# A change to a kernel

A Trainium2 kernel in raw Bass. Each change is traced through the code before it is run; then its result is given, and at the end why.

## The inputs

From the reference program:

~~~python
kernel_name = 'mk_gnn_preln_d1_gnn_r8_a41c92'
~~~

The reference program's inputs, by name, type and shape:

~~~text
x: float32 [12500, 64]
src: int32 [200000]
dst: int32 [200000]
edge_type_64: int32 [200000]
edge_weight1: float32 [200000, 1]
L0_gnn_basis: float32 [64, 64, 64]
L0_gnn_comp: float32 [64, 64]
L0_gnn_bias: float32 [64]
L0_gnn_res_w: float32 [64, 64]
L0_gnn_res_b: float32 [64]
L0_gnn_gamma: float32 [64]
L0_gnn_beta: float32 [64]
~~~

## The kernel

This version passes the check below. Parts that the changes do not touch are left out, as marked.

~~~python
import math
from contextlib import ExitStack
import concourse.bass as bass
from concourse import mybir
F32 = mybir.dt.float32
I32 = mybir.dt.int32
BF16 = mybir.dt.bfloat16
ALU = mybir.AluOpType
ACT = mybir.ActivationFunctionType
AX = mybir.AxisListType.X
P = 128
BANK = 512
LN_EPS = 1e-5
BN_EPS = 1e-5
GT = 8
GE = GT * P
CLS = 8
NZB = 4
ZT = 4
NZS = 4
NY = 36
NOH = 20
UT = 4
NAP = 4
LAG = 2
LNT = 14
HEAD = 512
HC = 4
HB = 8
NRING = 8
HEAD_ENDS = (209, 296, 362, 418, 467, HEAD)
HEAD_NODES = (5, 6, 7, 8, 9, 9)
SUM_NODES = 256
HALF = 32
NABS = 8
NHOH = 5
NHP = 3
REL_STEP = 1
WIN_BLOCK = 12
WINS = (36, 40, 46, 50, 54, 60, 64, 68, 72, 76, 82)
WIN = max(WINS)
DONE_GROUP, DONE_NODES, DONE_STEP = 176, 9216, 5
REGS = 32
SP_EVERY, SP_FIRST, NSP = 50, 58, 3
ACT_BATCH, ACT_REST, ACT_EPI, ACT_TILES, NACT = 13, 64, 10, 9, 2
def rgcn_kernel(nc, x, src, dst, etype, weight, basis, comp, bias, res_w, res_b, gamma, beta, out):
    N, F = x.shape
    E = src.shape[0]
    R = comp.shape[0]
    NT = math.ceil(N / P)
    LAST = N - (NT - 1) * P
    NQ = NT // 2
    NCH = math.ceil(NT * P / BANK)
    NCLS = R // CLS
    NG = math.ceil(E / GE)
    LE = E - (NG - 1) * GE
    NTILES = math.ceil(E / P)
    HG = HEAD // GT
    NGZ = NG - HG
    GA, GB = math.ceil(NGZ / 2), NGZ // 2
    EH = HEAD * P
    HR = HEAD // HC
    NHB = HEAD // HB
    NHK = len(HEAD_ENDS)
    NZT = NTILES - HEAD
    NLN = NT // LNT
# ... lines 67 to 69 left out
    NU = GT // UT
    units = [range(u * UT, min((u + 1) * UT, NZT)) for u in range(math.ceil(NZT / UT))]
    seq = [(HEAD + t, u, k, len(tiles)) for u, tiles in enumerate(units) for k, t in enumerate(tiles)]
    assert len(seq) == NZT
    unit_end = [n for n, (_, _, k, size) in enumerate(seq) if k == size - 1]
    act_tile_at = []
    for a in range(ACT_TILES):
        rows = (a + 1) * P
        if rows <= ACT_BATCH * NHB:
            act_tile_at.append(rows * (NZT * 0.82) / (ACT_BATCH * NHB) + 60)
        else:
            act_tile_at.append(NZT * 0.82 + (rows - ACT_BATCH * NHB) * 0.36 + 45)
    owner, queue_at, nsp, nact = {}, 0, 0, 0
    for u, tiles in enumerate(units):
        queue_at += len(tiles)
        if u >= len(units) - NU or u % NU < NU - 1:
            continue
        if nact < ACT_TILES and queue_at >= act_tile_at[nact]:
            owner[unit_end[u]] = ("act", nact)
            nact += 1
        elif queue_at >= SP_FIRST + SP_EVERY * nsp + nsp + nact:
            owner[unit_end[u]] = ("sp", nsp)
            nsp += 1
    assert nact == ACT_TILES
    tiles_of_queue = {q: [t for t in sorted(owner) if owner[t][0] == q] for q in ("sp", "act")}
    pool_tiles = [t for t in range(NZT) if t not in owner]
    pool_nth = {t: q for q, t in enumerate(pool_tiles)}
    def window(u):
        return WINS[u // (WIN_BLOCK * NU)]
    chunk_of = [sum(t >= end for end in HEAD_ENDS) for t in range(HEAD)]
    chunk_from = (0,) + HEAD_ENDS[:-1]
    METAS = ["key", "lo", "hi", ("idx", 0), ("rel", 0), ("wgt", 0), ("idx", 1), ("rel", 1), ("wgt", 1), "hstats", "zstats"]
    METAS_AT = 4
    HKEYS_AT, ZROWS_AT = 2, 3
    EPI = 2 * BANK
    NEPI = math.ceil(NT * P / EPI)
    EPI_EARLY = DONE_NODES // EPI
    epi_width = [min(BANK, NT * P // 2 - n * BANK) for n in range(NEPI)]
    done_unit = (DONE_GROUP - HG) * NU - 1
    epi_after = [unit_end[done_unit] + (n + 1) * DONE_STEP for n in range(EPI_EARLY)]
    assert DONE_NODES % EPI == 0 and epi_after[-1] + NOH + 1 < NZT
    DUMP = NT * P
    ROWS = DUMP + P
    head_items = [("centre", 0), ("spread", 0), ("factor", 0)]
# ... lines 114 to 118 left out
        if t + 1 in HEAD_ENDS:
            n = chunk_of[t]
            head_items += [("relations", n, r) for r in range(0, HALF, REL_STEP)] + [("flush", n)]
    HEAD_FROM, HEAD_UNTIL = 4, unit_end[done_unit] - 2 * NOH
    sums, done = [], 0
    for t in range(NZT):
        sums.append(("tile", t))
        until = len(head_items) * (t + 1 - HEAD_FROM) // (HEAD_UNTIL - HEAD_FROM)
        while done < min(until, len(head_items)):
            sums.append(head_items[done])
            done += 1
    assert done == len(head_items)
    table = nc.dram_tensor("z_table", [NCLS * N * CLS, F], F32)
    accd = nc.dram_tensor("acc_rows", [ROWS, F], F32)
    hd = nc.dram_tensor("head_rows", [NHB, P, HB * F], F32)
    wd = nc.dram_tensor("w_full", [P, HALF * F], F32)
    with ExitStack() as ctx:
        def sb(name, shape, dt=F32):
            return ctx.enter_context(nc.sbuf_tensor(name, shape, dt))
        def sem(name):
            return ctx.enter_context(nc.semaphore(name))
        ARENA = NT * P + SUM_NODES + 16
        NCLEAR, NSC = math.ceil(ARENA / 2048), SUM_NODES * HALF // 2048
        acc = sb("acc", [P, ARENA])
# ... lines 143 to 149 left out
        xp = res[:, :, :].bitcast(BF16).rearrange("p c (a n) -> p c a n", a=2)
# ... lines 151 to 154 left out
        def rest(size):
            free[0] += size
            assert free[0] <= NCH * BANK
            return rflat[:, free[0] - size:free[0]]
# ... lines 159 to 176 left out
        zst = sb("zst", [P, NZS, ZT, BANK])
        zflat = zst[:, :, :, :].rearrange("p s t n -> p (s t n)")
        wcopy = zst[:, NZS - 1, :, :].rearrange("p t n -> p (t n)").rearrange("p (r f) -> p r f", f=F)
        xo = zflat[:, 0:NT * F].rearrange("p (t f) -> p t f", f=F)
        sacc = zflat[:, 0:SUM_NODES * HALF]
        mom = sb("mom", [P, 4, NT])
        idx_all = sb("idx_all", [P, NG * GT], I32)
# ... lines 184 to 194 left out
        off_i = sb("off_i", [1, HEAD], I32)
        chunk_i = sb("chunk_i", [1, NHK], I32)
        chunk_f = sb("chunk_f", [1, NHK])
        over = sb("over", [1, 2 * NHK + NU * len(WINS)])
        hm = sb("hm", [P, 2, 3, HB])
        hw = sb("hw", [P, 2, HB, 2])
        ident = sb("ident", [P, P])
        stack2 = sb("stack2", [P, F])
# ... lines 203 to 209 left out
        cols = sb("cols", [P, 4])
        gstat = sb("gstat", [P, 2, 3, NU])
        base_i = sb("base_i", [1, NGZ * NU], I32)
        flag_f = sb("flag_f", [1, 2])
        flag_i = sb("flag_i", [1, 1], I32)
        bst = sb("bst", [P, NEPI, 6])
        halves = sb("halves", [P, 2])
        bmv = sb("bmv", [P, 10])
        wmean = sb("wmean", [P, P])
        wdiff = sb("wdiff", [P, P])
# ... lines 220 to 226 left out
        zps = ctx.enter_context(nc.psum_tensor("zps", [P, NZB, BANK], F32))
        aps = ctx.enter_context(nc.psum_tensor("aps", [P, 2, BANK], F32))
        mps = ctx.enter_context(nc.psum_tensor("mps", [P, 2, BANK], F32))
# ... lines 230 to 235 left out
        s_cst, s_pc = sem("s_cst"), sem("s_pc")
# ... lines 237 to 240 left out
        s_xo, s_xre = sem("s_xo"), sem("s_xre")
# ... lines 242 to 247 left out
        s_flag = sem("s_flag")
# ... lines 249 to 251 left out
        s_oh, s_agg, s_acc = sem("s_oh"), sem("s_agg"), sem("s_acc")
# ... lines 253 to 261 left out
        s_e1, s_eh, s_ey, s_bst, s_st, s_sc, s_o, s_oc, s_out = (
            sem(n) for n in ("s_e1", "s_eh", "s_ey", "s_bst", "s_st", "s_sc", "s_o", "s_oc", "s_out"))
        s_cols = sem("s_cols")
        AHEAD = 2
# ... lines 266 to 293 left out
        def bank_of(job):
            return zps[:, at[job] % NZB, :]
        NST = NCLS // ZT
        STORES = [(t, h) for t in range(NT) for h in range(NST)]
        zview = table[:, :].rearrange("(n r) f -> n (r f)", r=R)
        def head_due(n):
            return max(0, min(NHB, int((62 + 3.05 * n - 34) / (1.28 * HB))))
        def evac_done_of_store(n):
            return 1 + ZT * (n + 1)
        def table_landed(e):
            for k in range(NZS):
                e.wait_ge(s_zst[k], 16 * len(range(k, len(STORES), NZS)))
        def head_stored(e):
            for k in range(NRING):
                e.wait_ge(s_hst[k], 16 * len(range(k, NHB, NRING)))
        def fast_path_flag(e):
            e.wait_ge(s_flag, 1)
            return e.value_load(flag_i[0:1, 0:1], min_val=0, max_val=1)
        def fetch(e, regs, t, r, to, landed):
            ch, g = divmod(seq[t][1] // NU, GA)
            if r % REGS == 0:
                e.load(regs, last_rows[g:g + 1, ch, r:r + REGS])
            at_row = e.snap(regs[r % REGS], min_val=0, max_val=NCLS * N * CLS - 1)
            e.dma_start(to[r:r + 1, :], table[bass.ds(at_row, 1), :]).then_inc(landed, 16)
        def head_psum(t):
            return (mps[:, 0, :], mps[:, 1, :], zps[:, 0, :])[t % NHP]
        def unit_psum(u):
            return (aps[:, 0, :], aps[:, 1, :], zps[:, 1, :], zps[:, 2, :])[u % NAP]
        def halves_psum(n):
            return (zps[:, 0, :], zps[:, NZB - 1, :], mps[:, 0, :], mps[:, 1, :])[n % NZB]
        block = ctx.enter_context(nc.Block())
        @block.sync
        def _(e):
# ... lines 327 to 342 left out
            def store_head(b):
                e.wait_ge(s_hg[b % NRING], 16 * HB * (b // NRING + 1))
                e.dma_start(hd[b, :, :], ring[:, b % NRING, :, :].rearrange("p i f -> p (i f)")).then_inc(s_hst[b % NRING], 16)
# ... lines 346 to 381 left out
            with e.Else():
# ... lines 383 to 391 left out
                for j, t in enumerate(tiles_of_queue["sp"]):
                    if j >= NSP:
                        e.wait_ge(s_agg, tiles_of_queue["sp"][j - NSP] + 1)
                    for r in range(P):
                        fetch(e, regs, t, r, sp_rows[:, j % NSP, :], s_sp[j % NSP])
                e.wait_ge(s_rel, NHK)
            table_landed(e)
            e.dma_start(xo[:, 0:NT - 1, :], xv).then_inc(s_xre, 16)
            e.dma_start(xo[0:LAST, NT - 1, :], x[(NT - 1) * P:N, :]).then_inc(s_xre, 16)
            ov = out[0:(NT - 1) * P, :].rearrange("(t p) f -> p t f", p=P)
            for n, t0 in enumerate(range(0, NT, 8)):
                t1 = min(t0 + 8, NT - 1)
                e.wait_ge(s_oc, n + 1)
                e.dma_start(ov[:, t0:t1, :], xo[:, t0:t1, :]).then_inc(s_out, 16)
            e.dma_start(out[(NT - 1) * P:N, :], xo[0:LAST, NT - 1, :]).then_inc(s_out, 16)
            e.wait_ge(s_out, 16 * (math.ceil(NT / 8) + 1))
        @block.gpsimd
        def _(e):
            e.memset(ident[:, :], 0.0).then_inc(s_pc, 1)
            e.memset(stack2[:, :], 0.0).then_inc(s_pc, 1)
            e.memset(lower[:, :], 0.0).then_inc(s_pc, 1)
            e.memset(ones[:, :], 1.0)
            e.wait_ge(s_pc, 3)
            e.affine_select(out=ident[:, :], in_=ident[:, :], compare_op=ALU.not_equal, fill=1.0,
                            base=0, pattern=[[-1, P]], channel_multiplier=1).then_inc(s_cst, 1)
            e.affine_select(out=lower[:, :], in_=lower[:, :], compare_op=ALU.is_ge, fill=1.0,
                            base=0, pattern=[[1, P]], channel_multiplier=-1).then_inc(s_cst, 1)
            e.affine_select(out=stack2[:, :], in_=stack2[:, :], compare_op=ALU.not_equal, fill=1.0,
                            base=0, pattern=[[-1, F]], channel_multiplier=1).then_inc(s_pc, 1)
            e.wait_ge(s_pc, 4)
            e.affine_select(out=stack2[:, :], in_=stack2[:, :], compare_op=ALU.not_equal, fill=1.0,
                            base=-F, pattern=[[-1, F]], channel_multiplier=1).then_inc(s_cst, 1)
            e.iota(iota[:, :], [[1, max(HEAD_NODES) * HALF]], base=0, channel_multiplier=0,
                   allow_small_or_imprecise_dtypes=True).then_inc(s_cst, 1)
            e.iota(dumprow[:, :], [[1, 1]], base=DUMP, channel_multiplier=1,
                   allow_small_or_imprecise_dtypes=True).then_inc(s_cst, 1)
            e.wait_ge(s_hidx, 1)
            for t in range(HEAD):
                b, i = divmod(t, HB)
                if i == 0 and b >= NRING:
                    e.wait_ge(s_hst[b % NRING], 16 * (b // NRING))
                e.indirect_dma_start(out=ring[:, b % NRING, i, :], out_offset=None, in_=x,
                                     in_offset=bass.IndirectOffsetOnAxis(ap=idx_all[:, t:t + 1], axis=0)
                                     ).then_inc(s_hg[b % NRING], 16)
            flag = fast_path_flag(e)
            table_landed(e)
            with e.If(flag < 1):
                e.wait_ge(s_g["me"], 1)
                e.wait_ge(s_g["clr"], 16 * math.ceil(ROWS // P * F / 2048))
                with e.Fori(0, NTILES) as t:
                    e.tensor_copy(gidx[:, :], idx_all[:, bass.ds(t, 1)]).then_inc(s_g["idx"], 1)
                    e.wait_ge(s_g["idx"], t + 1)
                    e.sem_inc(s_g["go"], 1)
                    e.indirect_dma_start(out=gy[:, :], out_offset=None, in_=table[:, :],
                                         in_offset=bass.IndirectOffsetOnAxis(ap=gidx[:, :], axis=0)).then_inc(s_g["y"], 16)
                    e.wait_ge(s_g["sum"], t + 1)
                    e.sem_inc(s_g["go"], 1)
                    e.indirect_dma_start(out=accd[:, :], out_offset=bass.IndirectOffsetOnAxis(ap=gsidx[:, :], axis=0),
                                         in_=gsum[:, :], in_offset=None, compute_op=ALU.add).then_inc(s_g["add"], 16)
                    e.wait_ge(s_g["add"], t * 16 + 16)
            with e.Else():
                e.wait_ge(s_me, len(METAS))
                for q, t in enumerate(pool_tiles):
                    col = seq[t][0]
                    if q >= NY:
                        e.wait_ge(s_agg, pool_tiles[q - NY] + 1)
                    e.indirect_dma_start(out=ys[:, q % NY, :], out_offset=None, in_=table[:, :],
                                         in_offset=bass.IndirectOffsetOnAxis(ap=idx_all[:, col:col + 1], axis=0)
                                         ).then_inc(s_y[q % NY], 16)
        @block.scalar
        def _(e):
            def head_rows(arr):
                return arr[0:EH].rearrange("(p n) -> p n", p=HR)
# ... lines 465 to 475 left out
            def take(job, to, frm):
                e.wait_ge(s_pz, at[job] + 1)
                e.activation(to, frm, ACT.Copy).then_inc(s_ez, 1)
            def square(c):
                e.wait_ge(s_xc, c + 1)
                if c >= 2:
                    e.wait_ge(s_var, c - 1)
                e.activation(sq[:, c % 2, :, :], xr[:, c * LNT:(c + 1) * LNT, :], ACT.Square).then_inc(s_sq, 1)
            def deviation(c):
                e.wait_ge(s_var, c + 1)
                e.activation(mom[:, 3, c * LNT:(c + 1) * LNT], mom[:, 2, c * LNT:(c + 1) * LNT], ACT.Sqrt).then_inc(s_dev, 1)
# ... lines 487 to 503 left out
            def second_part(c):
                n = X0 + c
                w = min(BANK, NT * P - c * BANK)
                e.wait_ge(s_rem, n + 1)
                e.activation(xp[F:P, c, 0, 0:w], rem[F:P, n % 2, 0:w], ACT.Copy).then_inc(s_p2, 1)
            def products(c):
                for n in range(c * BANK // P * NST, min((c + 1) * BANK // P, NT) * NST):
                    t, h = STORES[n]
                    rows = LAST if t == NT - 1 else P
                    if n == NZS - 1:
                        e.wait_ge(s_wd, 16)
                    if n >= NZS:
                        e.wait_ge(s_zst[n % NZS], 16 * (n // NZS))
                    for i in range(ZT):
                        job = ("z", h * ZT + i, t)
                        take(job, zst[0:rows, n % NZS, i, :], bank_of(job)[0:rows, :])
# ... lines 520 to 541 left out
            def shifted(n):
                w = epi_width[n]
                e.wait_ge(s_e1, n + 1)
                e.activation(acc[:, n * EPI:n * EPI + w], halves_psum(n)[:, 0:w], ACT.Relu, bias=cols[:, 0:1]).then_inc(s_eh, 1)
            flag = fast_path_flag(e)
            with e.If(flag >= 1):
                def clear(to):
                    w = to.shape[1]
                    return e.activation(to, ones[:, 0:1].broadcast_to([P, w]), ACT.Copy, scale=0.0)
# ... lines 551 to 560 left out
                def fetch_rows(count):
                    for n in range(fetched_rows[0], min(fetched_rows[0] + count, ACT_TILES * P)):
                        a, r = divmod(n, P)
                        if r == 0 and a >= NACT:
                            e.wait_ge(s_agg, tiles_of_queue["act"][a - NACT] + 1)
                        fetch(e, regs, tiles_of_queue["act"][a], r, act_rows[:, a % NACT, :], s_act[a % NACT])
                        fetched_rows[0] = n + 1
# ... lines 568 to 595 left out
                            clear(sacc[:, a:a + 2048]).then_inc(s_flush, 1)
                fetch_rows(ACT_REST)
                for n in range(EPI_EARLY):
                    shifted(n)
                    fetch_rows(ACT_EPI)
                fetch_rows(ACT_TILES * P)
            with e.Else():
                for n in range(EPI_EARLY):
                    shifted(n)
            for n in range(EPI_EARLY, NEPI):
                shifted(n)
            e.wait_ge(s_st, 4)
            e.activation(bmv[:, 4:5], bmv[:, 3:4], ACT.Sqrt).then_inc(s_st, 1)
            e.wait_ge(s_st, 9)
            for n, w in enumerate(epi_width):
                y = acc[:, n * EPI:n * EPI + w]
                e.activation(y, y, ACT.Identity, scale=bmv[:, 6:7], bias=bmv[:, 8:9]).then_inc(s_sc, 1)
        @block.vector
        def _(e):
            steps = {s_dv: 0, s_tail: 0, s_g["fix"]: 0}
            def link(ins, s=s_dv):
                steps[s] += 1
                ins.then_inc(s, 1)
                e.wait_ge(s, steps[s])
# ... lines 620 to 623 left out
            def take_head(to_all):
                return e.tensor_copy(to_all[:, 0:HEAD].rearrange("p (g i) -> p i g", i=HC),
                                     mflat[:, 0:HC * P].rearrange("p (i g) -> p i g", i=HC)[:, :, 0:HR])
            def centre(c):
                t0, t1 = c * LNT, (c + 1) * LNT
                e.wait_ge(s_x[c], 32 if c == NLN - 1 else 16)
                link(e.tensor_reduce(mom[:, 0, t0:t1], xr[:, t0:t1, :], AX, ALU.add))
                link(e.tensor_scalar(mom[:, 1, t0:t1], mom[:, 0, t0:t1], 1.0 / F, None, ALU.mult))
                e.tensor_tensor(xr[:, t0:t1, :], xr[:, t0:t1, :],
                                mom[:, 1, t0:t1].unsqueeze(2).broadcast_to([P, LNT, F]), ALU.subtract).then_inc(s_xc, 1)
            def variance(c):
                t0, t1 = c * LNT, (c + 1) * LNT
                e.wait_ge(s_sq, c + 1)
                link(e.tensor_reduce(mom[:, 2, t0:t1], sq[:, c % 2, :, :], AX, ALU.add))
                e.tensor_scalar(mom[:, 2, t0:t1], mom[:, 2, t0:t1], 1.0 / F, LN_EPS, ALU.mult, ALU.add).then_inc(s_var, 1)
            def scale(c):
                t0, t1 = c * LNT, (c + 1) * LNT
                e.wait_ge(s_dev, c + 1)
                e.reciprocal(mom[:, 3, t0:t1], mom[:, 3, t0:t1]).then_inc(s_ln, 1)
            def duplicate(c):
                t0, t1 = c * BANK // P, min((c + 1) * BANK // P, NT)
                e.wait_ge(s_ln, math.ceil(t1 / LNT))
                if c >= 2:
                    e.wait_ge(s_pz, at["x", c - 2] + 1)
                e.tensor_tensor(xdup[:, c % 2, 0:t1 - t0, :, :],
                                xr[:, t0:t1, :].unsqueeze(2).broadcast_to([P, t1 - t0, 2, F]),
                                mom[:, 3, t0:t1].unsqueeze(2).unsqueeze(3).broadcast_to([P, t1 - t0, 2, F]),
                                ALU.mult).then_inc(s_dup, 1)
            def split(n):
# ... lines 653 to 672 left out
                else:
# ... lines 674 to 679 left out
                    link(e.tensor_copy(x2l[:, 0:w], rem[0:F, n % 2, 0:w]))
                    e.tensor_tensor(xp[0:F, c, 1, 0:w], rem[0:F, n % 2, 0:w], x2l[:, 0:w], ALU.subtract).then_inc(s_xo, 1)
            def stats_of_head():
                e.tensor_copy(base_h.rearrange("p (g i) -> p i g", i=HC),
# ... lines 684 to 695 left out
                e.tensor_copy(chunk_i[:, :], chunk_f[:, :])
                link(e.tensor_copy(off_i[:, :], base_h))
            def stats_of_groups():
                spans = over[:, 2 * NHK:].rearrange("p (h k) -> p h k", h=NU)
                e.tensor_copy(base_i[:, :].rearrange("p (g h) -> p h g", h=NU),
                              mps[0:1, 0, 0:NU * NGZ].rearrange("p (h g) -> p h g", h=NU))
                e.tensor_reduce(spans, mps[0:1, 1, 0:NU * NGZ].rearrange("p (h k g) -> p h k g", h=NU, g=WIN_BLOCK),
                                AX, ALU.max).then_inc(s_me, 1)
                e.wait_ge(s_me, len(METAS))
                e.tensor_reduce(flag_f[:, 0:1], base_i[:, done_unit + 1:NGZ * NU], AX, ALU.min)
                for k, w in enumerate(WINS):
                    last = e.tensor_scalar(spans[:, :, k:k + 1], spans[:, :, k:k + 1], float(w - 1), None, ALU.subtract)
                link(last)
                link(e.tensor_scalar(flag_f[:, 0:1], flag_f[:, 0:1], float(DONE_NODES), None, ALU.is_ge))
                link(e.tensor_reduce(flag_f[:, 1:2], over[:, :], AX, ALU.max))
                e.scalar_tensor_tensor(out=flag_i[:, :], in0=flag_f[:, 1:2], scalar=0.0, in1=flag_f[:, 0:1],
                                       op0=ALU.is_le, op1=ALU.mult).then_inc(s_flag, 1)
            def tiles_of(a):
                return a[0:HR, :].rearrange("p (c n) -> p c n", c=HC)
            def base_of_tiles():
                return hspan[0:HR, 0, :].unsqueeze(2).broadcast_to([HR, HC, P])
            def keys_of_head():
                e.wait_ge(s_hin, 16 * 3)
                e.tensor_reduce(hspan[0:HR, 0, :], tiles_of(hdst_i), AX, ALU.min)
                link(e.tensor_reduce(hspan[0:HR, 1, :], tiles_of(hdst_i), AX, ALU.max))
                link(e.tensor_tensor(hspan[0:HR, 1, :], hspan[0:HR, 1, :], hspan[0:HR, 0, :], ALU.subtract))
                e.tensor_scalar(hmod_i[0:HR, :], hety_i[0:HR, :], HALF - 1, None, ALU.bitwise_and)
                link(e.tensor_tensor(tiles_of(hkey_f), tiles_of(hdst_i), base_of_tiles(), ALU.subtract))
                link(e.scalar_tensor_tensor(out=hkey_f[0:HR, :], in0=hkey_f[0:HR, :], scalar=float(HALF), in1=hmod_i[0:HR, :],
                                            op0=ALU.mult, op1=ALU.add))
                link(e.tensor_scalar(hmask_f[0:HR, :], hety_i[0:HR, :], float(HALF), None, ALU.is_ge))
                link(e.tensor_tensor(hhi_f[0:HR, :], hlo_f[0:HR, :], hmask_f[0:HR, :], ALU.mult))
                e.tensor_tensor(hlo_f[0:HR, :], hlo_f[0:HR, :], hhi_f[0:HR, :], ALU.subtract).then_inc(s_met, 1)
            def rows_of_table(ch, g):
                def parts(a):
                    return a[0:g, ch, :].rearrange("p (h n) -> p h n", h=NU)
# ... lines 732 to 779 left out
            def moments(n):
                w = epi_width[n]
                y = acc[:, n * EPI:n * EPI + w]
                e.wait_ge(s_eh, n + 1)
                e.tensor_tensor(y, y, res[:, n, 0:w], ALU.add).then_inc(s_ey, 1)
                e.wait_ge(s_ey, n + 1)
                if n < NEPI - 1:
                    e.bn_stats(bst[:, n, :], y).then_inc(s_bst, 1)
                else:
                    e.bn_stats(bst[0:F, n, :], y[0:F, :])
                    e.bn_stats(bst[F:P, n, :], y[F:P, 0:w - (P - LAST)]).then_inc(s_bst, 1)
            flag = fast_path_flag(e)
            with e.If(flag < 1):
                e.wait_ge(s_g["ld"], 16 * 11)
                e.memset(wgt_all[E % P:P, NTILES - 1:NTILES], 0.0)
                e.tensor_copy(rel_all[:, 0:NTILES], rel_all[:, 0:NTILES].bitcast(I32))
                link(e.scalar_tensor_tensor(out=idx_all[:, 0:NTILES], in0=idx_all[:, 0:NTILES], scalar=float(R),
                                            in1=acc_i[:, 0:NTILES], op0=ALU.mult, op1=ALU.add), s_g["fix"])
                e.memset(acc[:, :], 0.0).then_inc(s_g["me"], 1)
                table_landed(e)
                e.memset(zflat[:, 0:2048], 0.0).then_inc(s_g["zero"], 1)
                e.wait_ge(s_g["me"], 1)
                with e.Fori(0, NTILES) as t:
                    e.tensor_copy(gdst[:, 0:1], rel_all[:, bass.ds(t, 1)])
                    e.tensor_copy(gdst[:, 1:2], wgt_all[:, bass.ds(t, 1)]).then_inc(s_g["mul"], 1)
                    e.wait_ge(s_g["mul"], t * 4 + 1)
                    e.tensor_scalar(gdstb[:, :], ones[:, :], gdst[:, 0:1], None, ALU.mult).then_inc(s_g["bcast"], 1)
                    e.wait_ge(s_g["row"], t + 1)
                    e.tensor_scalar(geq[:, :], mps[:, 0, 0:P], gdst[:, 0:1], None, ALU.is_equal).then_inc(s_g["mul"], 1)
                    e.tensor_tensor(gnum[:, 1:2], dumprow[:, :], gdst[:, 0:1], ALU.subtract)
                    e.wait_ge(s_g["mul"], t * 4 + 2)
# ... lines 811 to 829 left out
            with e.Else():
# ... lines 831 to 833 left out
                def add_up(u):
                    added[0] += 1
                    if u % GT == 0:
                        e.load(bases, base_i[0:1, u:u + GT])
                    base = e.snap(bases[u % GT], min_val=0, max_val=N - 1)
                    e.wait_ge(s_agg, unit_end[u] + 1)
                    e.wait_ge(s_acc, u + NCLEAR)
                    win = acc[:, bass.ds(base, window(u))]
                    e.tensor_tensor(win, win, unit_psum(u)[:, 0:window(u)], ALU.add).then_inc(s_acc, 1)
                def add_head(t):
                    b, i = divmod(t, HB)
                    w = HEAD_NODES[chunk_of[t]] * HALF
                    off = e.snap(regs[b % 2][i], min_val=0, max_val=SUM_NODES * HALF - w)
                    e.wait_ge(s_hagg, t + 1)
                    e.wait_ge(s_hadd, t)
                    e.wait_ge(s_flush, NSC * (chunk_of[t] + 1))
                    win = sacc[:, bass.ds(off, w)]
                    e.tensor_tensor(win, win, head_psum(t)[:, 0:w], ALU.add).then_inc(s_hadd, 1)
                for kind, t, *_ in sums:
# ... lines 853 to 893 left out
                    elif kind == "flush":
                        base = e.value_load(chunk_i[0:1, t:t + 1], min_val=0, max_val=N - 1)
                        e.wait_ge(s_rel, t + 1)
                        e.wait_ge(s_acc, NCLEAR + added[0])
                        win = acc[0:F, bass.ds(base, SUM_NODES)]
                        e.tensor_tensor(win, win, zps[0:F, NZB - 1, 0:SUM_NODES], ALU.add).then_inc(s_hout, 1)
                        e.wait_ge(s_hout, t + 1)
                for u in range(len(units) - LAG, len(units)):
                    add_up(u)
                e.wait_ge(s_acc, len(units) + NCLEAR)
                e.engine_nop().then_inc(s_sum, 1)
            for n in range(EPI_EARLY, NEPI):
                moments(n)
            upper = (NQ - 1) * P + LAST
            for h, nodes, sign in ((0, N - upper, 1.0), (1, upper, -1.0)):
                for to, factor in ((wmean, nodes / N), (wdiff, sign)):
                    for k in range(2):
                        e.tensor_scalar(to[h * F:(h + 1) * F, k * F:(k + 1) * F], stack2[h * F:(h + 1) * F, :], factor, None, ALU.mult)
            e.wait_ge(s_bst, NEPI)
            e.bn_aggr(halves[:, :], bst[:, :, :].rearrange("p a b -> p (a b)")).then_inc(s_st, 1)
            e.wait_ge(s_st, 2)
            link(e.tensor_copy(bmv[:, 0:3], mps[:, 0, 0:3]))
            link(e.tensor_tensor(bmv[:, 9:10], bmv[:, 2:3], bmv[:, 2:3], ALU.mult))
            e.scalar_tensor_tensor(out=bmv[:, 3:4], in0=bmv[:, 9:10], scalar=(N - upper) * upper / N / N,
                                   in1=bmv[:, 1:2], op0=ALU.mult, op1=ALU.add).then_inc(s_st, 1)
            e.wait_ge(s_st, 3)
            e.tensor_scalar(bmv[:, 3:4], bmv[:, 3:4], BN_EPS, None, ALU.add).then_inc(s_st, 1)
            e.wait_ge(s_st, 5)
            e.wait_ge(s_cols, 16 * 8)
            e.reciprocal(bmv[:, 5:6], bmv[:, 4:5]).then_inc(s_st, 1)
            e.wait_ge(s_st, 6)
            e.tensor_tensor(bmv[:, 6:7], bmv[:, 5:6], cols[:, 2:3], ALU.mult).then_inc(s_st, 1)
            e.wait_ge(s_st, 7)
            e.tensor_tensor(bmv[:, 7:8], bmv[:, 0:1], bmv[:, 6:7], ALU.mult).then_inc(s_st, 1)
            e.wait_ge(s_st, 8)
            e.tensor_tensor(bmv[:, 8:9], cols[:, 3:4], bmv[:, 7:8], ALU.subtract).then_inc(s_st, 1)
            e.wait_ge(s_xre, 32)
            for n, w in enumerate(epi_width):
                t0, k = 8 * n, w // P * 2
                e.wait_ge(s_o, n + 1)
                e.tensor_tensor(xo[:, t0:t0 + k, :], xo[:, t0:t0 + k, :],
                                zps[:, n % NZB, 0:k * F].rearrange("p (t f) -> p t f", f=F), ALU.add).then_inc(s_oc, 1)
        @block.tensor
        def _(e):
            def transpose(to, frm, k):
                return e.matmul(to, lhsT=frm, rhs=ident[0:k, 0:k], is_transpose=True, start=True, stop=True)
            def bank(job):
                if at[job] >= NZB:
                    e.wait_ge(*nth[jobs[at[job] - NZB]])
                return bank_of(job)
            def head_tiles(frm):
                for i in range(HC):
                    last = transpose(mflat[:, i * P:i * P + HR], frm[0:HR, i * P:(i + 1) * P], HR)
                return last
# ... lines 948 to 963 left out
            def transposed_x(c):
                b = bank(("x", c))
                t0, t1 = c * BANK // P, min((c + 1) * BANK // P, NT)
                e.wait_ge(s_dup, c + 1)
                for t in range(t0, t1):
                    last = transpose(b[:, (t - t0) * P:(t - t0 + 1) * P],
                                     xdup[:, c % 2, t - t0, :, :].rearrange("p a f -> p (a f)"), P)
                last.then_inc(s_pz, 1)
            def three_parts(to, stationary, moving):
                for a, (px, pw) in enumerate(((0, 0), (0, 1), (1, 2))):
                    last = e.matmul(to, lhsT=stationary(px, pw), rhs=moving(px, pw), start=(a == 0), stop=(a == 2))
                return last
            def product(c, t):
                b = bank(("z", c, t))
                ch, n0 = divmod(t * P, BANK)
                if c == 0 and n0 == 0:
                    e.wait_ge(s_xo, ch + 1)
                    e.wait_ge(s_p2, X0 + ch + 1)
                three_parts(b, lambda px, pw: xp[:, ch, px, n0:n0 + P],
                            lambda px, pw: wp[:, pw, c * CLS:(c + 1) * CLS, :].rearrange("p r f -> p (r f)")).then_inc(s_pz, 1)
            def residual(c):
                b = bank(("r", c))
                for ch in range(2 * c, min(2 * c + 2, NCH)):
                    tiles = min(BANK, NT * P - ch * BANK) // P
                    for h in range(2):
                        last = three_parts(
                            b[h * F:(h + 1) * F, (ch - 2 * c) * 2 * P:(ch - 2 * c) * 2 * P + tiles // 2 * P],
                            lambda px, pw: wp[:, pw, R, :],
                            lambda px, pw: xp[:, ch, px, 0:tiles * P].rearrange("p (t a n) -> p t a n", a=2, n=P)[:, :, h, :])
                last.then_inc(s_pz, 1)
            def meta(n):
                what = METAS[n]
                if n:
                    e.wait_ge(s_me, n)
                if what == "hstats":
                    for k in range(2):
                        for i in range(HC):
                            last = transpose(mps[0:1, k, i * P:i * P + HR], hspan[0:HR, k, i:i + 1], HR)
                    last.then_inc(s_mt, 1)
                elif what == "zstats":
                    for k, b in ((0, 0), (2, 1)):
                        for h in range(NU):
                            transpose(mps[0:1, b, h * NGZ:h * NGZ + GA], gstat[0:GA, 0, k, h:h + 1], GA)
                            last = transpose(mps[0:1, b, h * NGZ + GA:(h + 1) * NGZ], gstat[0:GB, 1, k, h:h + 1], GB)
                    last.then_inc(s_mt, 1)
                elif n < 3:
                    e.wait_ge(s_met, 1)
                    head_tiles({"key": hkey_f, "lo": hlo_f, "hi": hhi_f}[what]).then_inc(s_mt, 1)
                else:
                    frm, ch = {"idx": idx_f, "rel": rel_f, "wgt": wgt_f}[what[0]], what[1]
                    g = (GA, GB)[ch]
                    e.wait_ge(s_met, ch + 2)
                    for i in range(GT):
                        last = transpose(mflat[:, i * P:i * P + g], frm[0:g, ch, i * P:(i + 1) * P], g)
                    last.then_inc(s_mt, 1)
# ... lines 1019 to 1029 left out
            def sum_halves(n):
                if n == 0:
                    e.wait_ge(s_ez, emptied[s_ez])
                    e.wait_ge(s_me, len(METAS))
                if n >= NZB:
                    e.wait_ge(s_eh, n - NZB + 1)
                w = epi_width[n]
                both = acc[:, n * EPI:n * EPI + 2 * w].rearrange("p (t a n) -> p t a n", a=2, n=P)
                for h in range(2):
                    last = e.matmul(halves_psum(n)[h * F:(h + 1) * F, 0:w], lhsT=stack2[:, :], rhs=both[:, :, h, :],
                                    start=True, stop=True)
                last.then_inc(s_e1, 1)
            flag = fast_path_flag(e)
            with e.If(flag < 1):
# ... lines 1044 to 1050 left out
                for q in range(NQ):
                    if q >= 2:
                        e.wait_ge(s_g["back"], 16 + q - 1)
                    transpose(aps[:, q % 2, 0:P], xo[:, 2 * q:2 * q + 2, :].rearrange("p t f -> p (t f)"), P).then_inc(s_g["tp"], 1)
                e.wait_ge(s_sum, 1)
                for n in range(EPI_EARLY):
                    sum_halves(n)
            with e.Else():
                by_relation = sacc.rearrange("p (n r) -> p r n", r=HALF)
                e.wait_ge(s_ez, emptied[s_ez])
                for kind, t, *r in sums:
                    if kind == "tile":
# ... lines 1063 to 1073 left out
                        else:
                            j = owner[t][1]
                            e.wait_ge(s_act[j % NACT], 16 * P * (j // NACT + 1))
                            rows = act_rows[:, j % NACT, :]
                        e.wait_ge(s_oh, t + 1)
                        h, w = (k % 2) * F, window(u)
                        e.matmul(unit_psum(u)[h:h + F, 0:w], lhsT=rows, rhs=oh[:, t % NOH, 0:w],
                                 start=(k < 2), stop=(k >= size - 2)).then_inc(s_agg, 1)
                        if t in epi_after:
                            if t == epi_after[0]:
                                e.wait_ge(s_acc, done_unit + 1 + NCLEAR)
                                e.wait_ge(s_hout, NHK)
                            sum_halves(epi_after.index(t))
                    elif kind == "head":
                        w = HEAD_NODES[chunk_of[t]] * HALF
                        e.wait_ge(s_hab, t + 1)
# ... lines 1090 to 1118 left out
_INS = ["x", "src", "dst", "edge_type_64", "edge_weight1", "L0_gnn_basis", "L0_gnn_comp", "L0_gnn_bias",
        "L0_gnn_res_w", "L0_gnn_res_b", "L0_gnn_gamma", "L0_gnn_beta"]
def kernel(**inputs):
# ... lines 1122 to 1126 left out
    for name in _INS:
# ... lines 1128 to 1131 left out
        args.append(nc.dram_tensor(f"in_{name}", a.shape, mybir.dt.from_np(a.dtype), kind="ExternalInput").ap())
    shape = inputs["x"].shape
    args.append(nc.dram_tensor("out_x", shape, F32, kind="ExternalOutput").ap())
# ... lines 1135 to 1138 left out
~~~

## The check

Each version is built for the chip and then run in the instruction-level simulator with its race detector on. The run must end, and the outputs must be finite and agree with the reference within bounds. A version can fail by a data race, a semaphore race, a deadlock, NaN or inf, wrong values, a read of memory that it has not written, or a refusal by the build. The simulator fills memory that was never written with NaN and refuses most reads of bytes that still belong to an earlier tile.

## Change 1, to the kernel above

~~~diff
--- before.py
+++ after.py
@@ -39,10 +39,10 @@
 WIN_BLOCK = 12
 WINS = (36, 40, 46, 50, 54, 60, 64, 68, 72, 76, 82)
 WIN = max(WINS)
-DONE_GROUP, DONE_NODES, DONE_STEP = 176, 9216, 5
+DONE, DONE_STEP = ((176, 9), (187, 11)), 5
 REGS = 32
 SP_EVERY, SP_FIRST, NSP = 50, 58, 3
-ACT_BATCH, ACT_REST, ACT_EPI, ACT_TILES, NACT = 13, 64, 10, 9, 2
+ACT_BATCH, ACT_REST, ACT_EPI, ACT_MID, ACT_TILES, NACT = 14, 64, 10, 80, 9, 2
 def rgcn_kernel(nc, x, src, dst, etype, weight, basis, comp, bias, res_w, res_b, gamma, beta, out):
     N, F = x.shape
     E = src.shape[0]
@@ -103,11 +103,16 @@
     HKEYS_AT, ZROWS_AT = 2, 3
     EPI = 2 * BANK
     NEPI = math.ceil(NT * P / EPI)
-    EPI_EARLY = DONE_NODES // EPI
     epi_width = [min(BANK, NT * P // 2 - n * BANK) for n in range(NEPI)]
-    done_unit = (DONE_GROUP - HG) * NU - 1
-    epi_after = [unit_end[done_unit] + (n + 1) * DONE_STEP for n in range(EPI_EARLY)]
-    assert DONE_NODES % EPI == 0 and epi_after[-1] + NOH + 1 < NZT
+    done_from = [0] + [chunks for _, chunks in DONE]
+    done_unit = [(group - HG) * NU - 1 for group, _ in DONE]
+    EPI_EARLY = done_from[-1]
+    epi_after = [unit_end[done_unit[k]] + (n + 1) * DONE_STEP
+                 for k in range(len(DONE)) for n in range(done_from[k + 1] - done_from[k])]
+    assert epi_after == sorted(epi_after) and epi_after[-1] + NOH + 1 < NZT
+    epi_run = [2 * w // P for w in epi_width]
+    TAIL_ROWS = (N - (NEPI - 1) * EPI) // epi_run[-1]
+    assert N % 2 == 0 and (N - (NEPI - 1) * EPI) % epi_run[-1] == 0 and epi_run[-1] == 2 and BANK % epi_run[0] == 0
     DUMP = NT * P
     ROWS = DUMP + P
     head_items = [("centre", 0), ("spread", 0), ("factor", 0)]
@@ -119,7 +124,7 @@
         if t + 1 in HEAD_ENDS:
             n = chunk_of[t]
             head_items += [("relations", n, r) for r in range(0, HALF, REL_STEP)] + [("flush", n)]
-    HEAD_FROM, HEAD_UNTIL = 4, unit_end[done_unit] - 2 * NOH
+    HEAD_FROM, HEAD_UNTIL = 4, unit_end[done_unit[0]] - 2 * NOH
     sums, done = [], 0
     for t in range(NZT):
         sums.append(("tile", t))
@@ -177,7 +182,8 @@
         zst = sb("zst", [P, NZS, ZT, BANK])
         zflat = zst[:, :, :, :].rearrange("p s t n -> p (s t n)")
         wcopy = zst[:, NZS - 1, :, :].rearrange("p t n -> p (t n)").rearrange("p (r f) -> p r f", f=F)
-        xo = zflat[:, 0:NT * F].rearrange("p (t f) -> p t f", f=F)
+        xoflat = zflat[:, 0:NT * F]
+        xo = xoflat.rearrange("p (t f) -> p t f", f=F)
         sacc = zflat[:, 0:SUM_NODES * HALF]
         mom = sb("mom", [P, 4, NT])
         idx_all = sb("idx_all", [P, NG * GT], I32)
@@ -195,7 +201,7 @@
         off_i = sb("off_i", [1, HEAD], I32)
         chunk_i = sb("chunk_i", [1, NHK], I32)
         chunk_f = sb("chunk_f", [1, NHK])
-        over = sb("over", [1, 2 * NHK + NU * len(WINS)])
+        over = sb("over", [1, 2 * NHK + NU * len(WINS) + len(DONE)])
         hm = sb("hm", [P, 2, 3, HB])
         hw = sb("hw", [P, 2, HB, 2])
         ident = sb("ident", [P, P])
@@ -210,7 +216,7 @@
         cols = sb("cols", [P, 4])
         gstat = sb("gstat", [P, 2, 3, NU])
         base_i = sb("base_i", [1, NGZ * NU], I32)
-        flag_f = sb("flag_f", [1, 2])
+        flag_f = sb("flag_f", [1, 1])
         flag_i = sb("flag_i", [1, 1], I32)
         bst = sb("bst", [P, NEPI, 6])
         halves = sb("halves", [P, 2])
@@ -396,15 +402,19 @@
                         fetch(e, regs, t, r, sp_rows[:, j % NSP, :], s_sp[j % NSP])
                 e.wait_ge(s_rel, NHK)
             table_landed(e)
-            e.dma_start(xo[:, 0:NT - 1, :], xv).then_inc(s_xre, 16)
-            e.dma_start(xo[0:LAST, NT - 1, :], x[(NT - 1) * P:N, :]).then_inc(s_xre, 16)
-            ov = out[0:(NT - 1) * P, :].rearrange("(t p) f -> p t f", p=P)
-            for n, t0 in enumerate(range(0, NT, 8)):
-                t1 = min(t0 + 8, NT - 1)
+            def in_runs(rows, n):
+                n0, n1, run = n * EPI, min((n + 1) * EPI, N), epi_run[n]
+                return rows[n0:n1, :].rearrange("(i j) f -> i (j f)", j=run), xoflat[0:(n1 - n0) // run, n0 // P * F:(n0 // P + run) * F]
+            whole, run = (NEPI - 1) * EPI, epi_run[0]
+            e.dma_start(xoflat[:, 0:whole // P * F].rearrange("p (c r) -> p c r", c=NEPI - 1),
+                        x[0:whole, :].rearrange("(c i j) f -> i c (j f)", c=NEPI - 1, j=run)).then_inc(s_xre, 16)
+            rows, to = in_runs(x, NEPI - 1)
+            e.dma_start(to, rows).then_inc(s_xre, 16)
+            for n in range(NEPI):
+                rows, frm = in_runs(out, n)
                 e.wait_ge(s_oc, n + 1)
-                e.dma_start(ov[:, t0:t1, :], xo[:, t0:t1, :]).then_inc(s_out, 16)
-            e.dma_start(out[(NT - 1) * P:N, :], xo[0:LAST, NT - 1, :]).then_inc(s_out, 16)
-            e.wait_ge(s_out, 16 * (math.ceil(NT / 8) + 1))
+                e.dma_start(rows, frm).then_inc(s_out, 16)
+            e.wait_ge(s_out, 16 * NEPI)
         @block.gpsimd
         def _(e):
             e.memset(ident[:, :], 0.0).then_inc(s_pc, 1)
@@ -596,6 +606,8 @@
                             clear(sacc[:, a:a + 2048]).then_inc(s_flush, 1)
                 fetch_rows(ACT_REST)
                 for n in range(EPI_EARLY):
+                    if n == done_from[1]:
+                        fetch_rows(ACT_MID)
                     shifted(n)
                     fetch_rows(ACT_EPI)
                 fetch_rows(ACT_TILES * P)
@@ -696,20 +708,23 @@
                 e.tensor_copy(chunk_i[:, :], chunk_f[:, :])
                 link(e.tensor_copy(off_i[:, :], base_h))
             def stats_of_groups():
-                spans = over[:, 2 * NHK:].rearrange("p (h k) -> p h k", h=NU)
+                spans = over[:, 2 * NHK:2 * NHK + NU * len(WINS)].rearrange("p (h k) -> p h k", h=NU)
+                undone = over[:, 2 * NHK + NU * len(WINS):]
                 e.tensor_copy(base_i[:, :].rearrange("p (g h) -> p h g", h=NU),
                               mps[0:1, 0, 0:NU * NGZ].rearrange("p (h g) -> p h g", h=NU))
                 e.tensor_reduce(spans, mps[0:1, 1, 0:NU * NGZ].rearrange("p (h k g) -> p h k g", h=NU, g=WIN_BLOCK),
                                 AX, ALU.max).then_inc(s_me, 1)
                 e.wait_ge(s_me, len(METAS))
-                e.tensor_reduce(flag_f[:, 0:1], base_i[:, done_unit + 1:NGZ * NU], AX, ALU.min)
+                for k, u in enumerate(done_unit):
+                    last = e.tensor_reduce(undone[:, k:k + 1], base_i[:, u + 1:NGZ * NU], AX, ALU.min)
+                link(last)
+                for k, (_, chunks) in enumerate(DONE):
+                    e.tensor_scalar(undone[:, k:k + 1], undone[:, k:k + 1], -1.0, float(chunks * EPI), ALU.mult, ALU.add)
                 for k, w in enumerate(WINS):
                     last = e.tensor_scalar(spans[:, :, k:k + 1], spans[:, :, k:k + 1], float(w - 1), None, ALU.subtract)
                 link(last)
-                link(e.tensor_scalar(flag_f[:, 0:1], flag_f[:, 0:1], float(DONE_NODES), None, ALU.is_ge))
-                link(e.tensor_reduce(flag_f[:, 1:2], over[:, :], AX, ALU.max))
-                e.scalar_tensor_tensor(out=flag_i[:, :], in0=flag_f[:, 1:2], scalar=0.0, in1=flag_f[:, 0:1],
-                                       op0=ALU.is_le, op1=ALU.mult).then_inc(s_flag, 1)
+                link(e.tensor_reduce(flag_f[:, :], over[:, :], AX, ALU.max))
+                e.tensor_scalar(flag_i[:, :], flag_f[:, :], 0.0, None, ALU.is_le).then_inc(s_flag, 1)
             def tiles_of(a):
                 return a[0:HR, :].rearrange("p (c n) -> p c n", c=HC)
             def base_of_tiles():
@@ -783,11 +798,12 @@
                 e.wait_ge(s_eh, n + 1)
                 e.tensor_tensor(y, y, res[:, n, 0:w], ALU.add).then_inc(s_ey, 1)
                 e.wait_ge(s_ey, n + 1)
-                if n < NEPI - 1:
-                    e.bn_stats(bst[:, n, :], y).then_inc(s_bst, 1)
-                else:
-                    e.bn_stats(bst[0:F, n, :], y[0:F, :])
-                    e.bn_stats(bst[F:P, n, :], y[F:P, 0:w - (P - LAST)]).then_inc(s_bst, 1)
+                e.bn_stats(bst[:, n, :], y if n < NEPI - 1 else y[:, 0:TAIL_ROWS]).then_inc(s_bst, 1)
+            e.wait_ge(s_cst, 5)
+            for h, sign in ((0, 1.0), (1, -1.0)):
+                for to, factor in ((wmean, 0.5), (wdiff, sign)):
+                    for k in range(2):
+                        e.tensor_scalar(to[h * F:(h + 1) * F, k * F:(k + 1) * F], stack2[h * F:(h + 1) * F, :], factor, None, ALU.mult)
             flag = fast_path_flag(e)
             with e.If(flag < 1):
                 e.wait_ge(s_g["ld"], 16 * 11)
@@ -904,17 +920,12 @@
                 e.engine_nop().then_inc(s_sum, 1)
             for n in range(EPI_EARLY, NEPI):
                 moments(n)
-            upper = (NQ - 1) * P + LAST
-            for h, nodes, sign in ((0, N - upper, 1.0), (1, upper, -1.0)):
-                for to, factor in ((wmean, nodes / N), (wdiff, sign)):
-                    for k in range(2):
-                        e.tensor_scalar(to[h * F:(h + 1) * F, k * F:(k + 1) * F], stack2[h * F:(h + 1) * F, :], factor, None, ALU.mult)
             e.wait_ge(s_bst, NEPI)
             e.bn_aggr(halves[:, :], bst[:, :, :].rearrange("p a b -> p (a b)")).then_inc(s_st, 1)
             e.wait_ge(s_st, 2)
             link(e.tensor_copy(bmv[:, 0:3], mps[:, 0, 0:3]))
             link(e.tensor_tensor(bmv[:, 9:10], bmv[:, 2:3], bmv[:, 2:3], ALU.mult))
-            e.scalar_tensor_tensor(out=bmv[:, 3:4], in0=bmv[:, 9:10], scalar=(N - upper) * upper / N / N,
+            e.scalar_tensor_tensor(out=bmv[:, 3:4], in0=bmv[:, 9:10], scalar=0.25,
                                    in1=bmv[:, 1:2], op0=ALU.mult, op1=ALU.add).then_inc(s_st, 1)
             e.wait_ge(s_st, 3)
             e.tensor_scalar(bmv[:, 3:4], bmv[:, 3:4], BN_EPS, None, ALU.add).then_inc(s_st, 1)
@@ -983,13 +994,15 @@
                             lambda px, pw: wp[:, pw, c * CLS:(c + 1) * CLS, :].rearrange("p r f -> p (r f)")).then_inc(s_pz, 1)
             def residual(c):
                 b = bank(("r", c))
+                run = epi_run[c]
                 for ch in range(2 * c, min(2 * c + 2, NCH)):
-                    tiles = min(BANK, NT * P - ch * BANK) // P
+                    nodes = min(BANK, NT * P - ch * BANK)
+                    i0 = (ch - 2 * c) * BANK // run
                     for h in range(2):
                         last = three_parts(
-                            b[h * F:(h + 1) * F, (ch - 2 * c) * 2 * P:(ch - 2 * c) * 2 * P + tiles // 2 * P],
+                            b[h * F:(h + 1) * F, 0:epi_width[c]].rearrange("p (q i) -> p q i", i=P)[:, :, i0:i0 + nodes // run],
                             lambda px, pw: wp[:, pw, R, :],
-                            lambda px, pw: xp[:, ch, px, 0:tiles * P].rearrange("p (t a n) -> p t a n", a=2, n=P)[:, :, h, :])
+                            lambda px, pw: xp[:, ch, px, 0:nodes].rearrange("p (i q a) -> p a q i", a=2, q=run // 2)[:, h])
                 last.then_inc(s_pz, 1)
             def meta(n):
                 what = METAS[n]
@@ -1034,9 +1047,9 @@
                 if n >= NZB:
                     e.wait_ge(s_eh, n - NZB + 1)
                 w = epi_width[n]
-                both = acc[:, n * EPI:n * EPI + 2 * w].rearrange("p (t a n) -> p t a n", a=2, n=P)
+                both = acc[:, n * EPI:n * EPI + 2 * w].rearrange("p (i q a) -> p a q i", a=2, q=epi_run[n] // 2)
                 for h in range(2):
-                    last = e.matmul(halves_psum(n)[h * F:(h + 1) * F, 0:w], lhsT=stack2[:, :], rhs=both[:, :, h, :],
+                    last = e.matmul(halves_psum(n)[h * F:(h + 1) * F, 0:w], lhsT=stack2[:, :], rhs=both[:, h],
                                     start=True, stop=True)
                 last.then_inc(s_e1, 1)
             flag = fast_path_flag(e)
@@ -1080,10 +1093,11 @@
                         e.matmul(unit_psum(u)[h:h + F, 0:w], lhsT=rows, rhs=oh[:, t % NOH, 0:w],
                                  start=(k < 2), stop=(k >= size - 2)).then_inc(s_agg, 1)
                         if t in epi_after:
-                            if t == epi_after[0]:
-                                e.wait_ge(s_acc, done_unit + 1 + NCLEAR)
+                            n = epi_after.index(t)
+                            if n in done_from:
+                                e.wait_ge(s_acc, done_unit[done_from.index(n)] + 1 + NCLEAR)
                                 e.wait_ge(s_hout, NHK)
-                            sum_halves(epi_after.index(t))
+                            sum_halves(n)
                     elif kind == "head":
                         w = HEAD_NODES[chunk_of[t]] * HALF
                         e.wait_ge(s_hab, t + 1)
~~~

### Trace

1. The hunks in order.
 - Constants: `DONE` gets two stages, `ACT_BATCH` goes 13→14, and `ACT_MID = 80` is new.
 - `done_unit` becomes a list and `epi_after` spans both stages; `done_from`, `epi_run` and `TAIL_ROWS` are new.
 - `HEAD_UNTIL` uses the first stage. `xoflat` is a view of `zst`. `over` grows by two, `flag_f` shrinks to one.
 - Sync: x and out move in runs of consecutive nodes (`s_xre`, `s_oc`, `s_out`).
 - Scalar: an extra `fetch_rows(ACT_MID)`.
 - Vector: flag arithmetic; `bn_stats` of the tail; `wmean`/`wdiff` moved ahead of the flag; factor 0.25.
 - Tensor: strided order in `residual` and `sum_halves`; a second wait on `s_acc`.

2. Sizes. `epi_run[-1] == 2` requires NT = 8(NEPI−1)+2, and NT is a multiple of 14, so NT = 98 and NEPI = 13 fit. F = 64 follows from `F:P` halves. N then lies in 12417..12544, even; N = 12500 serves as the worked value: `TAIL_ROWS` = (12500−12288)/2 = 106. Eleven blocks of 12 windows give NGZ near 132, so NG near 196 and NZT near 1051. These are estimates; the asserts are also evaluated at build.

3. Node layout. Does every path agree? Node n·1024 + i·8 + 2q + a. In `sum_halves`, `"p (i q a) -> p a q i"` with `both[:, h]` writes column q·128+i on partition half a = h. In `residual(0)`, ch 1: i0 = 512//8 = 64, output view `(q i)` takes 4×64 columns, moving operand is 4×64. The same column q·128+i results. Chunk 12: run 2, q = 1, ch 24 has 256 nodes, i0 = 0, 128 columns. The final add reads `zps` in (t f) with t = 2q+a, which is j in `(j f)` of the DMA rows. The layouts match.

4. PSUM in `residual`. Does the second ch's `start=True` spoil the first's sum? The Trainium skill says such a start clears written bits over the bank and touched quadrants, not data. Each three-matmul group finishes before the next begins and columns are disjoint, so the sums survive.

5. DMA shapes. Whole: 12288 = 12·128·8, destination 128×12×512, source `i c (j f)` likewise. Tail: 106×128 into `xoflat[0:106, 6144:6272]`. Two increments of 16 satisfy `e.wait_ge(s_xre, 32)`. Stores: 13 with 16 each, and `s_out` waits for 16·13; `s_oc` also rises 13 times. Rows 106..127 of the last chunk are added but not stored. Are they unwritten? Columns 6144.. are slot 3 of `zst`, which holds earlier full-row stores (128 rows for all tiles but the last), so the bytes are initialised.

6. Statistics. Each partition counts 12·512+106 = 6250 = N/2, so both halves weigh 0.5 and the between-half term is 0.25·d². Padding columns 106..127 are excluded by `y[:, 0:TAIL_ROWS]`. Arithmetic agrees.

7. `wmean` moved. Who writes `stack2` first? `e.wait_ge(s_cst, 5)` needs ident, lower, stack2, iota and dumprow, exactly five increments on gpsimd, all before its wait on `s_hidx`. Nothing there depends on vector, so no cycle, and all five are required, so no ambiguity. Readers of `wmean` still follow the `s_st` increment on `bn_aggr`, later in the same vector queue.

8. Flag. `undone` is reduced from `base_i`, linked, then turned into chunks·1024 − min; the `spans` subtractions follow and `link(last)` covers the earlier vector writes. The maximum over all of `over` being ≤ 0 gives 1. All slots of `over` have writers: the head part as before, `spans`, and `undone`. A false flag only selects the general path.

9. Second stage on tensor. `done_unit` = [223, 245]; `unit_end` = 895 and 983; `epi_after` = 900..940 by 5, then 988, 993. 993+21 = 1014 < 1051. At n = 9 the wait is `s_acc` ≥ 246 + NCLEAR. Can vector reach `add_up(245)`? With LAG 2 it follows about unit 247 (tiles 988..991); one-hots run 20 tiles ahead, needing `s_agg` about 972, already reached. It has the same five-tile offset as stage one. Chunks 9 and 10 end at 11264, and the flag guarantees later bases are at least that, so no later window touches them. Banks: n = 9 reuses chunk 5's, guarded by `s_eh` ≥ 6.

10. Scalar's late fetches. Rows: 14·64 = 896, +64 = 960, +90 = 1050, +80 = 1130 before `shifted(9)`, then 1140, 1150, 1152. Slot reuse: row 1024 waits for act tile 6, placed near tile 927; it is reached after `shifted(6)`, which follows tile 930. Tile 7 near 959 has its rows after `shifted(6)`. Tile 8 near 999 needs all 1152 rows; `shifted(10)` follows tile 993, ahead of 999. No cycle.

11. Scalar's batch fetches. Row 128a of the main part falls in batch ⌊128a/14⌋ and waits for act tile a−2. a = 2: batch 18, tile 183. a = 3: batch 27, tile 311. a = 4: batch 36, tile 431. a = 5: batch 45, tile 559. Assuming three preparation items per batch, one per head tile and 33 per chunk end, about 902 items spread over 851 tiles. At tile 431, tensor has passed about 452 items; head 288 (batch 36) sits near 432, head 296 near 476. If the fetch follows its batch's activations, tensor has everything it needs and advances. If the fetch came first in the batch, tensor would wait on head 288 while scalar waits on tile 431. The order inside lines 568 to 595 is left out, as is the exact item list, so this stays open as a risk and is not shown to be a fault. a = 5 is alike: only heads 360 and 361 of batch 45 precede tile 559. a = 6 (batch 54, head 432 near item 729; tile 679 at about 715) is clear either way.

12. Weighing. The printed lines show no race, wrong value or illegal operand. The riskiest new access is `sum_halves(9)` reading accumulator columns while additions continue; it is closed by `e.wait_ge(s_acc, done_unit[done_from.index(n)] + 1 + NCLEAR)` with the new `undone` test. The remaining risk is a deadlock from the tighter batch fetch, in unseen lines. The forecast is that it passes.

Verdict before the run: it passes the check (chance of passing: 75 in 100).

### Result

The version deadlocked.

~~~text
DeadlockException: Deadlock detected!
simulate(): machine quiescent with 13 timeline(s) still parked — deadlock:
  Core 0: DVE waits for ACT, ACT waits for PE, PE waits for DVE.
  The program has branches, so an instruction said to be still to come may never run.
  Core 0: DVE is stuck at I-43607 (TensorReduce, kernel.py:891): s_hsq (Sem206) is 37 and must be >= 38. ACT I-31394 (Activation, kernel.py:583) would add 1, but comes 19 instructions after I-31341, where ACT is stuck; 26 more instructions would add to it.
  Core 0: ACT is stuck at I-31341 (TensorLoad, kernel.py:321): s_agg (Sem201) is 418 and must be >= 432. PE I-56092 (Matmult, kernel.py:1093) would add 1, but PE is stuck at it; 632 more instructions would add to it.
  Core 0: PE is stuck at I-56092 (Matmult, kernel.py:1093): s_oh (Sem200) is 418 and must be >= 419. DVE I-43611 (TensorScalarPtr, kernel.py:874) would add 1, but comes 2 instructions after I-43607, where DVE is stuck; 632 more instructions would add to it.
  Core 0: PL is stuck at I-22128 (RegisterMove, just before 
~~~

## Trying a fix

Step 11 raised this wait but held it safe if the fetch follows its batch's activations; the vector engine's lead was not counted. ACT waits in `fetch` for `s_agg` 432, which is tile 431. DVE waits for `s_hsq` 38, likely batch 37, which ACT supplies 19 instructions later. PE waits at tile 418 for `s_oh` 419, two instructions behind DVE's stop. The message is cut at PL. `ACT_BATCH` 14 puts row 512, the first of act tile 4, in batch 36, and its slot is freed by act tile 2 at 431. A repair must put slot reuse later relative to the batches. At 13, row 512 falls in batch 39 and act tile 2 near 459; every later reuse moves too, without a third slot.

~~~diff
--- before.py
+++ after.py
@@ -43,5 +43,5 @@
 REGS = 32
 SP_EVERY, SP_FIRST, NSP = 50, 58, 3
-ACT_BATCH, ACT_REST, ACT_EPI, ACT_MID, ACT_TILES, NACT = 14, 64, 10, 80, 9, 2
+ACT_BATCH, ACT_REST, ACT_EPI, ACT_MID, ACT_TILES, NACT = 13, 64, 10, 80, 9, 2
 def rgcn_kernel(nc, x, src, dst, etype, weight, basis, comp, bias, res_w, res_b, gamma, beta, out):
     N, F = x.shape
~~~

Batch fetches and tile owners return to the schedule that passed, with `HEAD_UNTIL` unchanged. Late rows become 832, 896, 986 and, after `ACT_MID`, 1066 before `shifted(9)`. Row 1024 waits for act tile 6 near 930, already behind tile 940; act tile 7 near 976 and act tile 8 near 1022 get their rows in time. The second stage and the new layout have not yet run to the end, so a hidden fault there is the remaining risk. Chance of passing: 85 in 100.

The patched version passed the check.

The pass confirms that the cycle is gone and that the second stage and node layout run to the end; it was not run on a chip. The patch cures the fault but gives up the batch of 14. The try's "act tile 2 near 459" is, exactly, tile 463: 457.8 rounds up to a `queue_at` of 464. Its "must put slot reuse later" is too strict: an earlier release, or a third slot if it fits, could break this cycle too. `act_tile_at` still assumes an even pace, and no printed assert guards the order. Lines 114 to 118, 568 to 595 and 853 to 893 are left out, so the places of the batches in the queues of ACT and DVE rest on the message and on counts, not on printed code.

## Why change 1 failed

An in-order engine may wait for a slot only if the release does not need work queued behind that wait; the rule comes from the message and the code. The formula in `act_tile_at` assumes an even pace, but each `HEAD_ENDS` adds 33 items. At 13, batch 39 lies behind those of head 296, near tile 470 by estimate, after tile 463. The same queue orders would hang a chip (not run).

The trace in hindsight. Step 11's "tensor has everything it needs and advances" is false, and step 12's forecast of a pass failed with it. A count could have tested it. `head_items = [("centre", 0), ("spread", 0), ("factor", 0)]` stands before the loop, which suggests that each batch's preparation runs ahead of its heads. With heads through 287, one chunk end and 38 preparations, the count is 288 + 33 + 114 = 435 items. That is near tile 414; the message has the stall a little later, after tile 417, which is still before 431. So either placement of the fetch stalls.

Its a = 5 case was left unsettled too: batch 46's preparation would fall near item 567, about tile 538, before 559, if it stood before head 360. The stall after tile 417 (about item 438, so some 292 heads) suggests a place part-way through the batch before, after head 361's chunk end, which is clear of 559 (not run). In the patched version row 640 moves to batch 49.

Step 9's "one-hots run 20 tiles ahead" was assumed from `NOH`. The 20 slots only bound the lead: at the stall `s_oh` and `s_agg` are both 418, so there was no lead left to carry PE past DVE's wait. NZT = 1051 was right: 418 + 1 + 632.

To carry over. When a change moves a slot-reuse wait or its release in an in-order queue, place both in the real interleaved item list, not on an average pace. Then check whether the awaited work needs, directly or through another engine, anything queued behind the wait; here that was the next batch's output.
